# A change to a kernel

A Trainium2 kernel in Tile for eight cores. Each change is traced through the code before it is run; then its result is given, and at the end why.

## The inputs

From the reference program:

~~~python
kernel_name = 'mk_prb_d1_jaxref_r8_0222c1'
~~~

The reference program's inputs, by name, type and shape, before any split over the cores:

~~~text
L0_attn_q_input: bfloat16 [4, 512, 256]
L0_attn_Wq: bfloat16 [256, 256]
L0_attn_bq: bfloat16 [256]
L0_attn_Wk: bfloat16 [16, 256]
L0_attn_bk: bfloat16 [16]
L0_attn_Wv: bfloat16 [16, 256]
L0_attn_bv: bfloat16 [16]
L0_attn_Wo: bfloat16 [256, 256]
L0_attn_bo: bfloat16 [256]
L0_ffn_w_router: bfloat16 [256, 32]
L0_ffn_corr_bias: bfloat16 [32]
L0_ffn_gate_w: bfloat16 [32, 256, 176]
L0_ffn_up_w: bfloat16 [32, 256, 176]
L0_ffn_down_w: bfloat16 [32, 176, 256]
L0_ffn_sh_gate_w: bfloat16 [256, 352]
L0_ffn_sh_up_w: bfloat16 [256, 352]
L0_ffn_sh_down_w: bfloat16 [352, 256]
~~~

## The kernel

This version passes the check below.

~~~python
import concourse.bass as bass
import concourse.tile as tile
from concourse import mybir
from concourse.masks import make_identity
BF = mybir.dt.bfloat16
F32 = mybir.dt.float32
ALU = mybir.AluOpType
ACT = mybir.ActivationFunctionType
AX = mybir.AxisListType
T = 512
NT = 4
D = 256
E = 32
EL = 16
M = 176
NH = 8
JG = 11
JR = 2 * JG
JT = JR + 2
SAFE2 = 4900.0
ALL8 = [list(range(8))]
PE, DVE, ACTE, POOL, SP = (mybir.EngineType.PE, mybir.EngineType.DVE, mybir.EngineType.Activation, mybir.EngineType.Pool, mybir.EngineType.SP)
def input_shard_spec():
    b = ("core_a", "core_b")
    return {
        "L0_attn_q_input": (b, None, None),
        "L0_attn_Wq": ("hbm", None),
        "L0_attn_bq": ("hbm",),
        "L0_attn_Wo": (None, "hbm"),
        "L0_ffn_gate_w": ("hbm", None, None),
        "L0_ffn_up_w": ("hbm", None, None),
        "L0_ffn_down_w": ("hbm", None, None),
        "L0_ffn_sh_gate_w": (None, "hbm"),
        "L0_ffn_sh_up_w": (None, "hbm"),
        "L0_ffn_sh_down_w": ("hbm", None),
    }
def kernel(tc, ins, outs):
    nc = tc.nc
    out = outs[0]
    x_d = ins["L0_attn_q_input"]
    with (
        tc.sbuf_pool(name="const", bufs=1) as cp,
        tc.sbuf_pool(name="wts", bufs=1) as wp,
        tc.sbuf_pool(name="act", bufs=1) as ap,
        tc.sbuf_pool(name="small", bufs=1) as sp,
        tc.sbuf_pool(name="work", bufs=4) as kp,
        tc.manual_schedule(),
    ):
        ident = cp.tile([128, 128], BF, name="ident")
        make_identity(nc, ident[:])
        ones = cp.tile([128, 128], BF, name="ones")
        nc.vector.memset(ones[:], 1.0)
        bq_r = wp.tile([1, 2, 4, 32], BF, name="bq_r")
        bk_r = wp.tile([1, 4, 32], BF, name="bk_r")
        nc.vector.memset(bq_r[:], 0.0)
        nc.vector.memset(bk_r[:], 0.0)
        nc.vector.memset(bk_r[:, :, 16:17], 1.0)
        x_sb = ap.tile([128, NT, D], BF, name="x_sb")
        xr = x_d[0, :, :].rearrange("(n p) d -> p n d", p=128)
        wq_sb = wp.tile([128, D], BF, name="wq_sb")
        wkv_sb = wp.tile([32, D], BF, name="wkv_sb")
        wr = wp.tile([128, 2, E], BF, name="wr")
        gw = wp.tile([128, 2, EL, M], BF, name="gw")
        uw = wp.tile([128, 2, EL, M], BF, name="uw")
        dw = wp.tile([128, JT, D], BF, name="dw")
        cbias = wp.tile([128, E], BF, name="cbias")
        wo_sb = wp.tile([128, 2, 128], BF, name="wo_sb")
        bo_b = wp.tile([128, D], BF, name="bo_b")
        nc.sync.dma_start(out=x_sb[:, 0:2, :], in_=xr[:, 0:2, :])
        nc.scalar.dma_start(out=x_sb[:, 2:4, :], in_=xr[:, 2:4, :])
        nc.sync.dma_start(out=wq_sb[:], in_=ins["L0_attn_Wq"][:, :])
        nc.scalar.dma_start(out=wkv_sb[0:16, :], in_=ins["L0_attn_Wk"][:, :])
        nc.gpsimd.dma_start(out=wkv_sb[16:32, :], in_=ins["L0_attn_Wv"][:, :])
        nc.gpsimd.dma_start(out=bq_r[:, :, :, 0:16], in_=ins["L0_attn_bq"][:].rearrange("(o s j d) -> o (s j) d", o=1, s=2, j=4))
        nc.gpsimd.dma_start(out=bk_r[:, :, 0:16], in_=ins["L0_attn_bk"][:].unsqueeze(0).unsqueeze(0).broadcast_to([1, 4, 16]))
        nc.scalar.preload_act_table_set("natural_log_exp_and_others")
        sgw = wp.tile([128, 2, M], BF, name="sgw")
        suw = wp.tile([128, 2, M], BF, name="suw")
        bv_b = wp.tile([128, 17], BF, name="bv_b")
        def ffn_load(w, nm, g, k):
            nc.sync.dma_start(out=w[:, k, g * 8 : (g + 1) * 8, :],
                              in_=ins[nm][g * 8 : (g + 1) * 8, :, :].rearrange("e (p k) m -> k p e m", k=2)[k])
        nc.sync.dma_start(out=sgw[:], in_=ins["L0_ffn_sh_gate_w"][:, :].rearrange("(p k) m -> p k m", k=2))
        nc.sync.dma_start(out=suw[:], in_=ins["L0_ffn_sh_up_w"][:, :].rearrange("(p k) m -> p k m", k=2))
        ffn_load(gw, "L0_ffn_gate_w", 0, 0)
        nc.sync.dma_start(out=wr[:], in_=ins["L0_ffn_w_router"][:, :].rearrange("(p k) e -> p k e", k=2))
        nc.sync.dma_start(out=bv_b[:, 0:16], in_=ins["L0_attn_bv"][:].partition_broadcast(128))
        ffn_load(gw, "L0_ffn_gate_w", 0, 1)
        nc.sync.dma_start(out=cbias[:], in_=ins["L0_ffn_corr_bias"][:].partition_broadcast(128))
        ffn_load(uw, "L0_ffn_up_w", 0, 0)
        ffn_load(uw, "L0_ffn_up_w", 0, 1)
        nc.sync.dma_start(out=wo_sb[:], in_=ins["L0_attn_Wo"][:, :].rearrange("(n p) h -> p n h", p=128))
        nc.sync.dma_start(out=bo_b[:], in_=ins["L0_attn_bo"][:].partition_broadcast(128))
        for w, nm in ((gw, "L0_ffn_gate_w"), (uw, "L0_ffn_up_w")):
            for k in range(2):
                ffn_load(w, nm, 1, k)
        for g in range(2):
            nc.sync.dma_start(out=dw[:, g * JG : (g + 1) * JG, :],
                              in_=ins["L0_ffn_down_w"][g * 8 : (g + 1) * 8, :, :].rearrange("e m h -> (e m) h").rearrange("(p j) h -> p j h", j=JG))
        nc.sync.dma_start(out=dw[:, JR, :], in_=ins["L0_ffn_sh_down_w"][0:128, :])
        nc.gpsimd.memset(dw[:, JR + 1, :], 0.0)
        nc.sync.dma_start(out=dw[0:48, JR + 1, :], in_=ins["L0_ffn_sh_down_w"][128:176, :])
        wqT = wp.tile([128, 2, 2, 4, 32], BF, name="wqT")
        wkT = wp.tile([128, 2, 4, 32], BF, name="wkT")
        wvT = wp.tile([128, 2, 17], BF, name="wvT")
        eps = sp.tile([128, 1], F32, name="eps")
        nc.vector.memset(wqT[:], 0.0)
        nc.vector.memset(bv_b[:, 16:17], 1.0)
        nc.vector.memset(eps[:], 1e-5)
        nc.vector.memset(wkT[:], 0.0)
        nc.vector.memset(wvT[:], 0.0)
        kz = ap.tile([128, 4, T], BF, name="kz")
        kf = ap.tile([128, T], BF, name="kf")
        hsel = sp.tile([128, 4], BF, name="hsel")
        nc.gpsimd.memset(hsel[:], 0.0)
        for j in range(4):
            nc.gpsimd.memset(hsel[32 * j : 32 * j + 32, j : j + 1], 1.0)
        nmask = cp.tile([128, 128], F32, name="nmask")
        nc.gpsimd.memset(nmask[:], 0.0)
        nc.gpsimd.affine_select(out=nmask[:], in_=nmask[:], pattern=[[-1, 128]], base=0, channel_multiplier=1,
                                compare_op=ALU.is_gt, fill=-1e30)
        mpad = ap.tile([128, NT, 4, 32], BF, name="mpad")
        nc.gpsimd.memset(mpad[:], 0.0)
        shw = wp.tile([128, 2, 128], BF, name="shw")
        nc.gpsimd.memset(shw[:], 0.0)
        nc.gpsimd.tensor_copy(out=shw[:, :, 0:48], in_=sgw[:, :, 128:176])
        nc.gpsimd.tensor_copy(out=shw[:, :, 64:112], in_=suw[:, :, 128:176])
        pid = nc.gpsimd.partition_id()
        e_lo = (pid % 2) * EL
        stats = sp.tile([128, NT, 6], F32, name="stats")
        mv = sp.tile([128, NT, 2], F32, name="mv")
        rstd = sp.tile([128, NT], F32, name="rstd")
        xn = ap.tile([128, NT, D], BF, name="xn")
        xnT = ap.tile([128, 2, T], BF, name="xnT")
        xT = ap.tile([128, 2, T], BF, name="xT")
        qT = ap.tile([128, 2, T], BF, name="qT")
        sq = ap.tile([128, 3, T], BF, name="sq")
        v1 = ap.tile([128, NT, 17], BF, name="v1")
        woT = wp.tile([128, D], BF, name="woT")
        bcol = sp.tile([128, 3], F32, name="bcol")
        lgs = sp.tile([128, NT + 1, E], F32, name="lgs")
        flag = sp.tile([128, 1], mybir.dt.int32, name="flag")
        at = ap.tile([128, NT, 128], BF, name="at")
        hT = ap.tile([128, JT, T], BF, name="hT")
        nc.gpsimd.memset(hT[:, JR + 1, :], 0.0)
        cB = ap.tile([128, 2, T], BF, name="cB")
        mrow = sp.tile([128, NT, 4], F32, name="mrow")
        def square(eng, i, t):
            eng.tensor_tensor(out=sq[:, i, :], in0=t, in1=t, op=ALU.mult)
        with tc.psum_pool(name="ps_p", bufs=1) as pp:
            xn_ps = [pp.tile([128, 2, 2, 128], BF, name=f"xn_ps{m}", tag="ab"[m]) for m in range(2)]
            warm = pp.tile([128, T], F32, name="warm", tag="c")
            xt_ps = [pp.tile([128, 2, 2, 128], BF, name="xt_ps0", tag="d")]
            b_ps = pp.tile([128, 3], F32, name="b_ps", tag="e")
            q0 = [None, pp.tile([128, 256], F32, name="q0_ps1", tag="f")]
            xt_ps.append(pp.tile([128, 2, 2, 128], BF, name="xt_ps1", tag="g"))
            w_ps = pp.tile([128, 2, 256], BF, name="w_ps", tag="h")
            def warmup(n):
                for i in range(n):
                    nc.tensor.matmul(warm[:], lhsT=ones[:], rhs=ones[:].unsqueeze(1).broadcast_to([128, 4, 128]), start=True, stop=True)
            def xt(m):
                for n in (2 * m, 2 * m + 1):
                    for k in range(2):
                        nc.tensor.transpose(xt_ps[m][:, n % 2, k, :], x_sb[:, n, k::2], ident[:])
            def xtcopy(m):
                nc.vector.tensor_copy(
                    out=xT[:, :, m * 256 : (m + 1) * 256].rearrange("p k (n t) -> p n k t", n=2), in_=xt_ps[m][:])
            def rs(m):
                r2 = rstd[:, 2 * m : 2 * m + 2]
                nc.scalar.activation(out=r2, in_=mv[:, 2 * m : 2 * m + 2, 1], func=ACT.Ln, bias=eps[:])
                nc.scalar.activation(out=r2, in_=r2, func=ACT.Exp, scale=-0.5)
            def xnorm(m):
                for n in (2 * m, 2 * m + 1):
                    nc.vector.tensor_scalar(out=xn[:, n, :], in0=x_sb[:, n, :], scalar1=mv[:, n, 0:1], scalar2=rstd[:, n : n + 1],
                                            op0=ALU.subtract, op1=ALU.mult)
            def xnt(m):
                for n in (2 * m, 2 * m + 1):
                    for k in range(2):
                        nc.tensor.transpose(xn_ps[m][:, n % 2, k, :], xn[:, n, k::2], ident[:])
                nc.vector.tensor_copy(
                    out=xnT[:, :, m * 256 : (m + 1) * 256].rearrange("p k (n t) -> p n k t", n=2), in_=xn_ps[m][:])
            def kcopy(eng, m, t):
                o = kf[:, m * 256 : (m + 1) * 256]
                if eng is nc.scalar:
                    nc.scalar.activation(out=o, in_=t, func=ACT.Identity, bias=bcol[:, 2:3])
                else:
                    eng.tensor_scalar(out=o, in0=t, scalar1=bcol[:, 2:3], scalar2=None, op0=ALU.add)
            def qcopy(eng, s, lo, hi, t):
                if eng is nc.scalar:
                    nc.scalar.activation(out=qT[:, s, lo:hi], in_=t, func=ACT.Identity, scale=0.25, bias=bcol[:, s : s + 1])
                else:
                    eng.tensor_scalar(out=qT[:, s, lo:hi], in0=t, scalar1=0.25, scalar2=bcol[:, s : s + 1], op0=ALU.mult, op1=ALU.add)
            def proj(t, w, lo, hi):
                for k in range(2):
                    nc.tensor.matmul(t, lhsT=w[:, k].rearrange("p j d -> p (j d)"), rhs=xnT[:, k, lo:hi], start=(k == 0), stop=(k == 1))
            warmup(5)
            for m in range(2):
                for n in (2 * m, 2 * m + 1):
                    nc.vector.bn_stats(out=stats[:, n, :], in_=x_sb[:, n, :])
                for n in (2 * m, 2 * m + 1):
                    nc.vector.bn_aggr(out=mv[:, n, :], in_=stats[:, n, :])
            xt(0)
            rs(0)
            rs(1)
            warmup(1)
            for k in range(2):
                nc.tensor.transpose(w_ps[:, k, 0:128], wq_sb[:, k::2], ident[:])
                nc.tensor.transpose(w_ps[:, k, 128:160], wkv_sb[:, k::2], ident[0:32, 0:32])
            xt(1)
            xnorm(0)
            nc.vector.tensor_copy(out=wkT[:, :, :, 0:16], in_=w_ps[:, :, 128:144].unsqueeze(2).broadcast_to([128, 2, 4, 16]))
            nc.scalar.copy(out=wqT[:, :, :, :, 0:16].rearrange("p k s j d -> p k (s j) d"),
                           in_=w_ps[:, :, 0:128].rearrange("p k (a d) -> p k a d", d=16))
            nc.scalar.preload_act_table_set("exp_and_others")
            xnorm(1)
            warmup(1)
            xnt(0)
            for s in range(2):
                nc.tensor.matmul(b_ps[:, s : s + 1], lhsT=bq_r[:, s, :, :].rearrange("o j d -> o (j d)"), rhs=ones[0:1, 0:1], start=True, stop=True)
            nc.tensor.matmul(b_ps[:, 2:3], lhsT=bk_r[:].rearrange("o j d -> o (j d)"), rhs=ones[0:1, 0:1], start=True, stop=True)
            nc.vector.tensor_scalar(out=bcol[:, 0:2], in0=b_ps[:, 0:2], scalar1=0.25, scalar2=None, op0=ALU.mult)
            nc.vector.tensor_copy(out=bcol[:, 2:3], in_=b_ps[:, 2:3])
            xnt(1)
            k0_ps = pp.tile([128, 256], F32, name="k0_ps", tag="a")
            k1_ps = pp.tile([128, 256], F32, name="k1_ps", tag="c")
            q0[0] = pp.tile([128, 256], F32, name="q0_ps0", tag="e")
            proj(k0_ps[:], wkT, 0, 256)
            proj(q0[0][:], wqT[:, :, 0], 0, 256)
            proj(k1_ps[:], wkT, 256, T)
            proj(q0[1][:], wqT[:, :, 0], 256, T)
            qcopy(nc.scalar, 0, 0, 256, q0[0][:])
            qcopy(nc.scalar, 0, 256, T, q0[1][:])
            kcopy(nc.vector, 0, k0_ps[:])
            kcopy(nc.vector, 1, k1_ps[:])
            nc.vector.tensor_copy(out=wvT[:, :, 0:16], in_=w_ps[:, :, 144:160])
            xtcopy(0)
            xtcopy(1)
            square(nc.gpsimd, 0, qT[:, 0, :])
        with (
            tc.psum_pool(name="ps_st", bufs=2, reuse_waits="tile") as pst,
            tc.psum_pool(name="ps_f", bufs=3, reuse_waits="tile") as pf,
            tc.psum_pool(name="ps_o", bufs=1, reuse_waits="tile") as po,
        ):
            def ab(s, pair):
                return [[(hh, c, s, 2 * pair + hh, sb) for c, sb in cb for hh in range(2)] for cb in (((0, 0),), ((0, 1), (384, 3)))]
            UNITS = []
            for pair in range(2):
                UNITS += ab(0, pair)
                UNITS.append([(hh, s * 256, s, 2 * pair + hh, 2) for s in range(2) for hh in range(2)])
            UNITS += [ab(1, pair)[i] for i in range(2) for pair in range(2)]
            PV_AT = {5: (0, 0), 7: (0, 1), 10: (1, 0), 11: (1, 1)}
            REDO = ab(0, 0) + ab(0, 1) + [[(j // 2, j % 2 * 256, 0, j, 2) for j in range(4)]]
            REDO_PV_AT = {6: (0, 0), 7: (0, 1)}
            qTf = qT[:].rearrange("p s t -> p (s t)")
            q1 = pf.tile([128, T], F32, name="q1_ps", tag="f")
            def logits():
                t = po.tile([128, T], F32, name="lg_ps", tag="o")
                lg = t[:, 0 : (NT + 1) * E].rearrange("p (n e) -> p n e", e=E)
                v_ps = t[:, 192 : 192 + NT * 17].rearrange("p (n d) -> p n d", d=17)
                for n in range(NT):
                    for k in range(2):
                        nc.tensor.matmul(v_ps[:, n, :], lhsT=xnT[:, k, n * 128 : (n + 1) * 128], rhs=wvT[:, k, :], start=(k == 0), stop=(k == 1))
                for k in range(2):
                    nc.tensor.matmul(lg[:, NT, :], lhsT=ones[:], rhs=wr[:, k, :], start=(k == 0), stop=(k == 1))
                for n in range(NT):
                    for k in range(2):
                        nc.tensor.matmul(lg[:, n, :], lhsT=xT[:, k, n * 128 : (n + 1) * 128], rhs=wr[:, k, :], start=(k == 0), stop=(k == 1))
                nc.vector.tensor_tensor(out=v1[:], in0=v_ps, in1=bv_b[:].unsqueeze(1).broadcast_to([128, NT, 17]), op=ALU.add)
                nc.vector.tensor_copy(out=lgs[:], in_=lg)
                square(nc.vector, 1, qT[:, 1, :])
                square(nc.vector, 2, kf[:])
            def first():
                p = newp(UNITS[0])
                for lo, hi in ((0, 256), (256, T)):
                    st = pst.tile([128, 2, T], F32, name="st", tag="st")
                    for hh in range(2):
                        r = slice(32 * hh, 32 * hh + 32)
                        nc.tensor.matmul(st[:, hh, lo:hi], lhsT=kf[r, 0:128], rhs=qT[r, 0, lo:hi], start=True, stop=True, skip_group_check=True)
                    nc.scalar.activation(out=p[:, :, lo:hi], in_=st[:, :, lo:hi], func=ACT.Exp)
                    if lo == 0:
                        proj(q1[:], wqT[:, :, 1], 0, T)
                        qcopy(nc.vector, 1, 0, T, q1[:])
                mask(UNITS[0], p)
            pu = {}
            def scores(unit, reg):
                if reg is None:
                    whole = pst.tile([128, 2, T], F32, name="st", tag="st")
                    st = [whole[:, hh, :] for hh in range(2)]
                else:
                    st = [pf.tile([128, T], F32, name=f"s{hh}_ps", tag="f")[:] for hh in range(2)]
                for hh, c, s, j, sb in unit:
                    w = T - 128 * sb
                    if reg is None:
                        r = slice(32 * j, 32 * j + 32)
                        nc.tensor.matmul(st[hh][:, c : c + w], lhsT=kf[r, sb * 128 : (sb + 1) * 128], rhs=qT[r, s, sb * 128 :],
                                         start=True, stop=True, skip_group_check=True)
                    else:
                        nc.tensor.matmul(st[hh][:, c : c + w], lhsT=kz[:, j, sb * 128 : (sb + 1) * 128],
                                         rhs=qTf[:, bass.ds(reg * T + sb * 128, w)], start=True, stop=True, skip_group_check=True)
                return (whole[:], st) if reg is None else (None, st)
            def newp(unit):
                p = kp.tile([128, 2, T], BF, name="p", tag="p", bufs=8)
                for hh, c, s, j, sb in unit:
                    pu[s, j, sb] = p[:, hh, c : c + T - 128 * sb]
                return p
            def mask(unit, p):
                p = p[:].rearrange("p h (a t) -> p h a t", a=4)
                cs = sorted({c // 128 for _, c, _, _, _ in unit})
                for a in (slice(0, 4, 2),) if cs == [0, 2] else cs:
                    d = p[:, :, a, :]
                    nc.gpsimd.affine_select(out=d, in_=d, pattern=[[0, 2], [0, 2], [1, 128]] if cs == [0, 2] else [[0, 2], [1, 128]], base=0,
                                            channel_multiplier=-1, compare_op=ALU.is_gt, fill=0.0)
            def pv(s, j, o):
                for n in range(NT):
                    for sb in range(n + 1):
                        nc.tensor.matmul(o[:, j, n, :], lhsT=pu[s, j, sb][:, (n - sb) * 128 : (n - sb + 1) * 128], rhs=v1[:, sb, :],
                                         start=(sb == 0), stop=(sb == n))
            def norm(s, o):
                den = kp.tile([128, 4, NT, 1], F32, name="den")
                nc.vector.tensor_scalar(out=den[:], in0=o[:, :, :, 16:17], scalar1=1e-37, scalar2=None, op0=ALU.max)
                nc.vector.reciprocal(out=den[:], in_=den[:])
                nc.vector.tensor_tensor(out=at[:, :, bass.ds(s * 64, 64)].rearrange("p n (h d) -> p h n d", d=16), in0=o[:, :, :, 0:16],
                                        in1=den[:].broadcast_to([128, 4, NT, 16]), op=ALU.mult)
            def row_max(s):
                for n in range(NT):
                    w = (n + 1) * 128
                    nh = min(4, T // w)
                    for j in range(0, 4, nh):
                        t = po.tile([128, T], F32, name="s_ps", tag="o")
                        tv = t[:, 0 : nh * w].rearrange("p (j s) -> p j s", j=nh)
                        nc.tensor.matmul(tv, lhsT=qTf[:, bass.ds(s * T + n * 128, 128)], rhs=kz[:, j : j + nh, 0:w], start=True, stop=True)
                        nc.vector.tensor_tensor(out=tv[:, :, w - 128 : w], in0=tv[:, :, w - 128 : w],
                                                in1=nmask[:].unsqueeze(1).broadcast_to([128, nh, 128]), op=ALU.add)
                        nc.vector.tensor_reduce(out=mrow[:, n, j : j + nh], in_=tv, axis=AX.X, op=ALU.max, negate=True)
                    if n == 0:
                        nc.vector.memset(mrow[0:1, 0, :], 0.0)
                    nc.vector.tensor_copy(out=mpad[:, n, :, 16:17], in_=mrow[:, n, :].unsqueeze(2))
                t = po.tile([128, T], BF, name="mt_ps", tag="o")
                for n in range(NT):
                    nc.tensor.transpose(t[:, n * 128 : (n + 1) * 128], mpad[:, n, :, :].rearrange("p j d -> p (j d)"), ident[:])
                qs = qTf[:, bass.ds(s * T, T)]
                nc.vector.tensor_tensor(out=qs, in0=qs, in1=t[:], op=ALU.add)
            b2 = sp.tile([128, 128], BF, name="b2")
            nc.gpsimd.memset(b2[:], 0.0)
            def bound():
                qn = po.tile([128, NT, 3, 4], F32, name="qn_ps", tag="o")
                for n in range(NT):
                    for s in (0, 1):
                        nc.tensor.matmul(qn[:, n, s, :], lhsT=sq[:, s, n * 128 : (n + 1) * 128], rhs=hsel[:], start=True, stop=True)
                    nc.tensor.matmul(qn[:, n, 2, 0:1], lhsT=sq[:, 2, n * 128 : (n + 1) * 128], rhs=hsel[:, 0:1], start=True, stop=True)
                yield
                nc.vector.tensor_reduce(out=b2[:, 0:1], in_=qn[:, :, 0:2, :], axis=AX.XYZ, op=ALU.max)
                nc.vector.tensor_reduce(out=b2[:, 32:33], in_=qn[:, :, 2, 0:1], axis=AX.XY, op=ALU.max)
                yield
                br = po.tile([128, 128], F32, name="br_ps", tag="o")
                nc.tensor.matmul(br[:], lhsT=b2[:], rhs=ident[:], start=True, stop=True)
                yield
                b1 = sp.tile([128, 2], F32, name="b1")
                nc.vector.tensor_reduce(out=b1[0:33, 0:1], in_=br[0:33, :], axis=AX.X, op=ALU.max)
                nc.vector.tensor_tensor(out=b1[0:1, 1:2], in0=b1[0:1, 0:1], in1=b1[32:33, 0:1], op=ALU.mult)
                nc.vector.tensor_scalar(out=flag[0:1, :], in0=b1[0:1, 1:2], scalar1=SAFE2, scalar2=None, op0=ALU.is_le)
                yield
            r1 = sp.tile([128, NT, E], F32, name="r1")
            msk = sp.tile([128, NT, E], F32, name="msk")
            sc = sp.tile([128, NT, E], F32, name="sc")
            sfc = sp.tile([128, NT, E], F32, name="sfc")
            cmb = sp.tile([128, NT, EL], BF, name="cmb")
            def router():
                nc.gpsimd.tensor_tensor(out=r1[:], in0=lgs[:, NT, :].unsqueeze(1).broadcast_to([128, NT, E]),
                                                in1=mv[:, :, 0:1].broadcast_to([128, NT, E]), op=ALU.mult)
                nc.gpsimd.tensor_tensor(out=r1[:], in0=lgs[:, 0:NT, :], in1=r1[:], op=ALU.subtract)
                nc.gpsimd.tensor_tensor(out=r1[:], in0=r1[:], in1=rstd[:].unsqueeze(2).broadcast_to([128, NT, E]), op=ALU.mult)
                yield
                nc.scalar.activation(out=sc[:], in_=r1[:], func=ACT.Tanh, scale=0.5)
                yield
                nc.gpsimd.tensor_scalar(out=sc[:], in0=sc[:], scalar1=0.5, scalar2=0.5, op0=ALU.mult, op1=ALU.add)
                nc.gpsimd.tensor_tensor(out=sfc[:], in0=sc[:], in1=cbias[:].unsqueeze(1).broadcast_to([128, NT, E]), op=ALU.add)
                yield
                v4 = sfc[:].rearrange("p n (g a b) -> p (n g) a b", a=2, b=2)
                mx = sp.tile([128, NT * 8, 2], F32, name="mx")
                mn = sp.tile([128, NT * 8, 2], F32, name="mn")
                gs = sp.tile([128, NT * 8], F32, name="gs")
                nc.vector.tensor_tensor(out=mx[:], in0=v4[:, :, :, 0], in1=v4[:, :, :, 1], op=ALU.max)
                nc.vector.tensor_tensor(out=mn[:], in0=v4[:, :, :, 0], in1=v4[:, :, :, 1], op=ALU.min)
                nc.vector.tensor_tensor(out=mn[:], in0=mx[:], in1=mn[:], op=ALU.add)
                nc.vector.tensor_tensor(out=gs[:], in0=mx[:, :, 0], in1=mx[:, :, 1], op=ALU.add)
                nc.vector.tensor_tensor(out=mn[:, :, 0], in0=mn[:, :, 0], in1=mn[:, :, 1], op=ALU.max)
                nc.vector.tensor_tensor(out=gs[:], in0=gs[:], in1=mn[:, :, 0], op=ALU.max)
                yield
                t8 = sp.tile([128, NT, 8], F32, name="t8")
                for n in range(NT):
                    nc.vector.max(out=t8[:, n, :], in_=gs[:, n * 8 : (n + 1) * 8])
                pen = sp.tile([128, NT, 8], F32, name="pen")
                gs3 = gs[:].rearrange("p (n g) -> p n g", g=8)
                nc.vector.tensor_tensor(out=pen[:], in0=gs3, in1=t8[:, :, 3:4].broadcast_to([128, NT, 8]), op=ALU.is_lt)
                yield
                nc.vector.scalar_tensor_tensor(
                    out=msk[:].rearrange("p n (g a) -> p (n g) a", a=4),
                    in0=pen[:].rearrange("p n g -> p (n g)").unsqueeze(2).broadcast_to([128, NT * 8, 4]), scalar=-1e30,
                    in1=sfc[:].rearrange("p n (g a) -> p (n g) a", a=4), op0=ALU.mult, op1=ALU.add)
                t8b = sp.tile([128, NT, 8], F32, name="t8b")
                for n in range(NT):
                    nc.vector.max(out=t8b[:, n, :], in_=msk[:, n, :])
                nc.vector.tensor_tensor(out=msk[:], in0=msk[:], in1=t8b[:, :, 5:6].broadcast_to([128, NT, E]), op=ALU.is_ge)
                yield
            def cols(w, jt, k):
                if jt < JR:
                    g, j = divmod(jt, JG)
                    return w[:, k, g * 8 : (g + 1) * 8, :].rearrange("p e m -> p (e m)")[:, j::JG]
                return (sgw if w is gw else suw)[:, k, 0:128]
            def gate_up(jt, wide=False):
                if wide:
                    st = pst.tile([128, 2, T], F32, name="st", tag="st")
                g = st[:, 0, :] if wide else pf.tile([128, T], F32, name="g_ps", tag="f")[:]
                if jt == JT - 1:
                    for k in range(2):
                        nc.tensor.matmul(g, lhsT=shw[:, k, :], rhs=xnT[:, k, :], start=(k == 0), stop=(k == 1))
                    yield g[0:48, :]
                    yield g[0:48, :], g[64:112, :]
                    return
                for k in range(2):
                    nc.tensor.matmul(g, lhsT=cols(gw, jt, k), rhs=xnT[:, k, :], start=(k == 0), stop=(k == 1))
                yield g
                u = st[:, 1, :] if wide else pf.tile([128, T], F32, name="u_ps", tag="f")[:]
                for k in range(2):
                    nc.tensor.matmul(u, lhsT=cols(uw, jt, k), rhs=xnT[:, k, :], start=(k == 0), stop=(k == 1))
                yield g, u
            def early_tanh(jt, g):
                r = 128 if jt < JT - 1 else 48
                e = kp.tile([128, T], F32, name="eg", tag="eg", bufs=2)
                nc.scalar.activation(out=e[0:r, :], in_=g, func=ACT.Tanh, scale=0.5)
                return e[0:r, :]
            def early_half(jt, e, g):
                nc.vector.scalar_tensor_tensor(out=e, in0=e, scalar=1.0, in1=g, op0=ALU.add, op1=ALU.mult)
            def early_mul(jt, e, u):
                r = 128 if jt < JT - 1 else 48
                nc.vector.scalar_tensor_tensor(out=hT[0:r, jt, :], in0=e, scalar=0.5, in1=u, op0=ALU.mult, op1=ALU.mult)
            def attend(units, pv_at, fill=None, reg=None):
                for u in range(len(units) + 3):
                    if u == 0 and reg is None:
                        first()
                    elif u < len(units):
                        whole, st = scores(units[u], reg)
                        p = newp(units[u])
                        if reg is None:
                            nc.scalar.activation(out=p[:], in_=whole, func=ACT.Exp)
                        else:
                            for hh in range(2):
                                nc.scalar.activation(out=p[:, hh, :], in_=st[hh], func=ACT.Exp)
                        mask(units[u], p)
                    if u in pv_at:
                        s, pair = pv_at[u]
                        if pair == 0:
                            o = po.tile([128, 4, NT, 17], F32, name="o_ps", tag="o")
                        for hh in range(2):
                            pv(s, 2 * pair + hh, o)
                        if pair == 1:
                            norm(s if reg is None else reg, o)
                    if fill:
                        fill(u)
            gens, th, rt, bd = {}, {}, router(), bound()
            def gate(jt, *between):
                gens[jt] = gate_up(jt)
                g = next(gens[jt])
                for step in between:
                    next(step)
                th[jt] = early_tanh(jt, g)
                early_half(jt, th[jt], g)
            def up(jt, *between):
                u = next(gens[jt])[1]
                for step in between:
                    next(step)
                early_mul(jt, th[jt], u)
            ahead = {}
            def rows_gate(jt):
                ahead[jt] = gate_up(jt, wide=jt % 3 != 2)
                next(ahead[jt])
            def rows_up(jt):
                ahead[jt] = next(ahead[jt])
            def rows_pe(jt):
                rows_gate(jt)
                rows_up(jt)
            def rows_post(jt):
                g, u = ahead.pop(jt)
                sg = kp.tile([128, T], BF, name="sg")
                nc.scalar.activation(out=sg[:], in_=g, func=ACT.Silu)
                nc.vector.tensor_tensor(out=hT[:, jt, :], in0=u, in1=sg[:], op=ALU.mult)
            STEPS = {
                1: (logits, lambda: gate(JR), lambda: next(rt)),
                2: (lambda: up(JR, bd, bd),),
                3: (lambda: gate(JR + 1, bd, bd), lambda: up(JR + 1)),
                4: (lambda: next(rt), lambda: next(rt), lambda: gate(0)),
                5: (lambda: up(0), lambda: next(rt)),
                6: (lambda: gate(1),),
                7: (lambda: up(1), lambda: next(rt), lambda: rows_gate(2), lambda: next(rt)),
                9: (lambda: rows_up(2), lambda: rows_pe(3), lambda: nc.scalar.preload_act_table_set("silu_and_others")),
                11: (lambda: rows_post(2),),
            }
            def fill(u):
                for step in STEPS.get(u, ()):
                    step()
            attend(UNITS, PV_AT, fill)
            rows_pe(4)
            safe = nc.values_load(flag[0:1, 0:1], engines=(PE, DVE, ACTE, POOL, SP), min_val=0, max_val=1)
            with tc.If(safe < 1, preferred_fallthrough_block=True):
                nc.vector.memset(kz[:], 0.0)
                for j in range(4):
                    r = slice(32 * j, 32 * j + 32)
                    nc.vector.tensor_copy(out=kz[r, j, :], in_=kf[r, :])
                with tc.For_i(0, 2) as s:
                    row_max(s)
                    attend(REDO, REDO_PV_AT, reg=s)
                nc.scalar.preload_act_table_set("silu_and_others")
            xb = ap.tile([128, NT, D], F32, name="xb")
            cx = sp.tile([128, NT, EL, 16], BF, name="cx")
            nc.gpsimd.tensor_tensor(out=cmb[:], in0=msk[:, :, bass.ds(e_lo, EL)], in1=sc[:, :, bass.ds(e_lo, EL)], op=ALU.mult)
            nc.gpsimd.tensor_copy(out=cx[:], in_=cmb[:].unsqueeze(3).broadcast_to([128, NT, EL, 16]))
            for n in range(NT):
                nc.gpsimd.tensor_tensor(out=xb[:, n, :], in0=x_sb[:, n, :], in1=bo_b[:], op=ALU.add)
            atT = ap.tile([128, NT, 128], BF, name="atT")
            fin = ap.tile([128, NT, 4, D], BF, name="fin")
            out_r = out[:, :, :].rearrange("b (n p) d -> n p b d", p=128)
            def weigh(j0, j1, n):
                ts = slice(n * 128, (n + 1) * 128)
                nc.vector.tensor_tensor(out=hT[:, j0:j1, ts], in0=hT[:, j0:j1, ts],
                                        in1=cB[:, j0 // JG, ts].unsqueeze(1).broadcast_to([128, j1 - j0, 128]), op=ALU.mult)
            WEIGH = {15: (0, 6), 16: (6, JG), 18: (JG, 17), 20: (17, 19), 21: (19, 22)}
            for jt in range(3, JR):
                if jt not in ahead:
                    rows_pe(jt)
                rows_post(jt)
                if jt == 5:
                    t = po.tile([128, D], BF, name="tpo", tag="o")
                    for k in range(2):
                        nc.tensor.transpose(t[:, k * 128 : (k + 1) * 128], wo_sb[:, k, :], ident[:])
                    nc.scalar.copy(out=woT[:], in_=t[:])
                if jt in (9, 10):
                    t = po.tile([128, T], BF, name="cb_ps", tag="o")
                    for n in range(NT):
                        nc.tensor.transpose(t[:, n * 128 : (n + 1) * 128],
                                            cx[:, n, (jt - 9) * 8 : (jt - 8) * 8, :].rearrange("p e r -> p (e r)"), ident[:])
                    nc.scalar.copy(out=cB[:, jt - 9, :], in_=t[:])
                if jt == 6:
                    t = po.tile([128, T], BF, name="at_ps", tag="o")
                    for n in range(NT):
                        nc.tensor.transpose(t[:, n * 128 : (n + 1) * 128], at[:, n, :], ident[:])
                    nc.scalar.copy(out=atT[:].rearrange("p n t -> p (n t)"), in_=t[:])
                if jt in WEIGH:
                    weigh(*WEIGH[jt], 0)
            CH = ((0, 0, D), (1, 0, D), (2, 0, D), (3, 0, 144), (3, 144, 64), (3, 208, 48))
            every = [ap.tile([128, 8, w], BF, name=f"every{i}") for i, (_, _, w) in enumerate(CH)]
            with tc.collective(replica_groups=ALL8, shared_outs=[e[:] for e in every], sems=len(CH)) as cc:
                def finish(i):
                    n, c, w = CH[i]
                    cc.wait_inc(cc.sems[i], 16, acquire=[every[i][:]])
                    ev = every[i][:].rearrange("p (b two) d -> p b two d", two=2)
                    for h, q in ((1, nc.scalar), (0, nc.sync)):
                        b = slice(2 * h, 2 * h + 2)
                        nc.vector.tensor_tensor(out=fin[:, n, b, c : c + w], in0=ev[:, b, 0, :], in1=ev[:, b, 1, :], op=ALU.add)
                        if c + w == D:
                            q.dma_start(out=out_r[n][:, b, :], in_=fin[:, n, b, :])
                for i, (n, c, w) in enumerate(CH):
                    ts = slice(n * 128, (n + 1) * 128)
                    cs = slice(c, c + w)
                    y = pf.tile([128, w], F32, name="y_ps", tag="f")
                    nc.tensor.matmul(y[:], lhsT=atT[:, n, :], rhs=woT[:, cs], start=True, stop=False)
                    for m, jt in enumerate((JR, JR + 1, *range(JR))):
                        nc.tensor.matmul(y[:], lhsT=hT[:, jt, ts], rhs=dw[:, jt, cs], start=False, stop=(m == JT - 1))
                    if i < 2:
                        for m in ((1,), (2, 3))[i]:
                            weigh(0, JG, m)
                            weigh(JG, JR, m)
                    po_sb = ap.tile([128, w], BF, name=f"po_sb{i}")
                    nc.vector.scalar_tensor_tensor(out=po_sb[:], in0=xb[:, n, cs], scalar=0.5, in1=y[:], op0=ALU.mult, op1=ALU.add)
                    cc.remote_dma_broadcast_einops(every[i][:], po_sb[:], remote_sem=cc.sems[i], repeat="R p f -> S p R f")
                    if i in (1, 3):
                        finish(i // 2)
                for i in range(2, len(CH)):
                    finish(i)
~~~

## The check

Each version is built for the chip and then run in the instruction-level simulator with its race detector on. The run must end, and the outputs must be finite and agree with the reference within bounds. A version can fail by a data race, a semaphore race, a deadlock, NaN or inf, wrong values, a read of memory that it has not written, or a refusal by the build. The simulator fills memory that was never written with NaN and refuses most reads of bytes that still belong to an earlier tile. Tile gives a tile its slot at its first write; tiles of one tag take their slots in the order in which the code first writes them, while other ready work may be reordered; a deadlock over slots is found when the kernel is built.

## Change 1, to the kernel above

~~~diff
--- before.py
+++ after.py
@@ -287,7 +287,7 @@
                     whole = pst.tile([128, 2, T], F32, name="st", tag="st")
                     st = [whole[:, hh, :] for hh in range(2)]
                 else:
-                    st = [pf.tile([128, T], F32, name=f"s{hh}_ps", tag="f")[:] for hh in range(2)]
+                    st = [t[:] for t in again]
                 for hh, c, s, j, sb in unit:
                     w = T - 128 * sb
                     if reg is None:
@@ -409,9 +409,9 @@
                     return w[:, k, g * 8 : (g + 1) * 8, :].rearrange("p e m -> p (e m)")[:, j::JG]
                 return (sgw if w is gw else suw)[:, k, 0:128]
             def gate_up(jt, wide=False):
-                if wide:
+                if wide and jt != 3:
                     st = pst.tile([128, 2, T], F32, name="st", tag="st")
-                g = st[:, 0, :] if wide else pf.tile([128, T], F32, name="g_ps", tag="f")[:]
+                g = st[:, 0, :] if wide and jt != 3 else pf.tile([128, T], F32, name="g_ps", tag="f")[:]
                 if jt == JT - 1:
                     for k in range(2):
                         nc.tensor.matmul(g, lhsT=shw[:, k, :], rhs=xnT[:, k, :], start=(k == 0), stop=(k == 1))
@@ -421,6 +421,8 @@
                 for k in range(2):
                     nc.tensor.matmul(g, lhsT=cols(gw, jt, k), rhs=xnT[:, k, :], start=(k == 0), stop=(k == 1))
                 yield g
+                if jt == 3:
+                    st = pst.tile([128, 2, T], F32, name="st", tag="st")
                 u = st[:, 1, :] if wide else pf.tile([128, T], F32, name="u_ps", tag="f")[:]
                 for k in range(2):
                     nc.tensor.matmul(u, lhsT=cols(uw, jt, k), rhs=xnT[:, k, :], start=(k == 0), stop=(k == 1))
@@ -493,7 +495,7 @@
                 5: (lambda: up(0), lambda: next(rt)),
                 6: (lambda: gate(1),),
                 7: (lambda: up(1), lambda: next(rt), lambda: rows_gate(2), lambda: next(rt)),
-                9: (lambda: rows_up(2), lambda: rows_pe(3), lambda: nc.scalar.preload_act_table_set("silu_and_others")),
+                9: (lambda: rows_up(2), lambda: rows_gate(3), lambda: rows_up(3), lambda: nc.scalar.preload_act_table_set("silu_and_others")),
                 11: (lambda: rows_post(2),),
             }
             def fill(u):
@@ -501,6 +503,7 @@
                     step()
             attend(UNITS, PV_AT, fill)
             rows_pe(4)
+            again = [pf.tile([128, T], F32, name=f"s{hh}_ps", tag="f") for hh in range(2)]
             safe = nc.values_load(flag[0:1, 0:1], engines=(PE, DVE, ACTE, POOL, SP), min_val=0, max_val=1)
             with tc.If(safe < 1, preferred_fallthrough_block=True):
                 nc.vector.memset(kz[:], 0.0)
~~~

### Trace

1. Hunks in order. (a) In `scores`, the branch with `reg` set takes `st` from a list `again` and no longer makes two `pf` tiles per unit. (b) In `gate_up`, `jt == 3` no longer makes its `pst` tile first; its gate half goes to a `pf` tile, tag "f". (c) After the gate yield, `jt == 3` makes the `pst` tile "st", and `u = st[:, 1, :]`. (d) `STEPS[9]` spells `rows_pe(3)` as `rows_gate(3)` and `rows_up(3)`. (e) `again`, two `pf` tiles [128, 512] F32, is made before `values_load`.

2. Names first. `again` is a local of `kernel`, read as a free variable in `scores`. Calls with `reg is None` never evaluate it. The only call with `reg` set is `attend(REDO, REDO_PV_AT, reg=s)`, which comes after the assignment. `st[hh][:, c : c + w]` slices `t[:]`, the same form as before.

3. Is `st` bound for every `jt`? For jt=3, `wide = 3 % 3 != 2` is True. `g` takes the `pf` arm, `st` is bound after the yield, and `u` reads `st[:, 1, :]`. For jt=4, `wide` is True and `jt != 3`, so the old route holds. For jt=2, 5, 8 both halves are in `pf`. The early rows call with `wide=False` and jt of 22, 23, 0, 1. No unbound name appears.

4. Tag "f", three slots, by order of first write: q1 s0, g22 s1, u22 s2, g23 s0 (the last row makes only one), g0 s1, u0 s2, g1 s0, u1 s1, g2 s2, u2 s0, then the new g3 s1. g3 needs u1 gone. u1 is last read by `early_mul(1)`, issued in `up(1)` at u=7, two units before g3 at u=9. That DVE work depends on PE and ACT instructions issued at u=7 or earlier, so PE's wait points backwards.

5. Next come `again[0]` s2 and `again[1]` s0. They follow g2 and u2, whose readers are Silu and the multiply in `rows_post(2)` at u=11, before the If. g3 stays live in s1 across the branch until `rows_post(3)`. Does the branch need a third slot? REDO has five units, and the old code could rotate through three slots, but the new code uses only the two fixed tiles. Two slots are needed and two are free, so g3 starves nobody.

6. Tag "st", two slots of two banks. UNITS holds 10 units, 0 to 9. At u=9, `scores(units[9])` and its Exp come before `fill(9)`. st3 then replaces unit 8's tile, and st4 in `rows_pe(4)` replaces unit 9's; both are read by Exps already issued. The next "st" is at jt=6, after `rows_post(3)` and `rows_post(4)`. u3's later creation keeps st3 before st4.

7. Contents of `again` in the loop. Unit 0: sb=0, w=512, columns 0:512 in both halves. Unit 1: w=384 at 0, then sb=3, w=128 at 384, together 512. Unit 4: sb=2, w=256 at c=0 and 256. Every Exp over `st[hh]` therefore reads columns freshly written in the same unit, and no NaN or stale score can enter.

8. Reuse of one tile over units: unit 1's matmul into `again[0]` must follow unit 0's Exp. This is a WAR on one tile, which Tile tracks with its semaphores. Exp of unit 0 waits only on its own matmuls, so there is no cycle. From trip s=0 to s=1, the default loop back edge drains and barriers all engines.

9. Could a tile created outside the If but first written inside be lost or misplaced? The slot is given at the first write, inside the loop, and no other "f" tile is written between. After the branch g3 keeps s1 until `rows_post(3)`, and g5 and u5 take the two slots that `again` leaves. If the branch is skipped, u5 still has the `rows_post(2)` reads before it in ACT's and DVE's program order, and Tile owns these waits. How the builder prices a slot held over a loop is not in the printed lines.

10. Operands: Silu reads g3 from PSUM. The multiply has one PSUM input, `u`, and SBUF `sg`, which meets the Trainium skill's PSUM limit of one PSUM tensor input per VectorE instruction. Each matmul output is 512 fp32, one bank. Banks: 4 + 3 + 1 = 8, unchanged. g3 and u3 lie in different banks, each with its own start/stop pair, so neither group's `first_mm` clears the other.

11. Weighing: no wrong order, missing write or slot cycle was found. The riskiest new access is the first write of `again` inside the loop while g3 holds a slot. The line that closes it is `11: (lambda: rows_post(2),)`, which frees the two slots before the branch. The forecast is a pass, with residual risk in the builder's handling of a slot taken inside a loop.

Verdict before the run: it passes the check (chance of passing: 77 in 100).

### Result

The version passed the check.

## Why change 1 passed

A near version deadlocked:

~~~text
concourse.bass_interp.DeadlockException: Deadlock detected!
Tile s0_ps_704 (needed by I-631, BassTileConditionalBlock from kernel.py::507) is waiting for a slot of tag 'f' of pool 'ps_f' (bufs=3); only 1 of that tag's slots is held (by g_ps_557), but this control-flow block can't start until as many are free as its body uses.
If the tiles on a line above must be live at the same time, raise bufs= for their tag or give some of them another tag.
Core 0, ins I-800, InstTensorTensor from kernel.py::518 deadlocked waiting for instruction I-631, BassTileConditionalBlock from kernel.py::507 to start in instruction I-800
[cut]
~~~

From that version to this one:

~~~diff
--- before.py
+++ after.py
@@ -288,5 +288,5 @@
                     st = [whole[:, hh, :] for hh in range(2)]
                 else:
-                    st = [pf.tile([128, T], F32, name=f"s{hh}_ps", tag="f")[:] for hh in range(2)]
+                    st = [t[:] for t in again]
                 for hh, c, s, j, sb in unit:
                     w = T - 128 * sb
@@ -504,4 +504,5 @@
             attend(UNITS, PV_AT, fill)
             rows_pe(4)
+            again = [pf.tile([128, T], F32, name=f"s{hh}_ps", tag="f") for hh in range(2)]
             safe = nc.values_load(flag[0:1, 0:1], engines=(PE, DVE, ACTE, POOL, SP), min_val=0, max_val=1)
             with tc.If(safe < 1, preferred_fallthrough_block=True):
~~~

The weak place is the row held across the branch. g of row 3 occupies one "f" slot of `ps_f` (`bufs=3`) until `rows_post(3)`, which the code writes after `with tc.If(safe < 1`. The branch body must therefore manage with two.

It does, because `again = [pf.tile(...) for hh in range(2)]` makes just two tiles and `st = [t[:] for t in again]` reuses them for all five REDO units. Row 2's g and u have given up the other two slots at `rows_post(2)`, at u=11. Reuse is ordered unit by unit, and each unit rewrites all 512 columns before its Exp.

The near version made a fresh pair inside `scores` for every unit: ten requests per trip, rotating over the tag's slots. The message states the deciding rule: the block "can't start until as many are free as its body uses", while one slot "is held (by g_ps_557)", likely row 3's gate. Three slots being wanted is inferred, since two were free and did not suffice. That gate's release lies behind the block, so the block could not start. I-800, an InstTensorTensor, is listed as waiting for the block.

On a chip. No chip run of this version is shown, and a pass in the simulator leaves that open.

The trace in hindsight. The forecast was right. Step 5 decided it: "Two slots are needed and two are free". Step 8 has false words: "Exp of unit 0 waits only on its own matmuls". That Exp also writes `p` from `newp`, tag "p", `bufs=8`; it is the eleventh such tile, so it also needs the slot of an earlier tile and that tile's `pv` readers. Those are issued by u=11, so no cycle follows. The slot sequences of steps 4, 5 and 6 recount correctly. Step 9 left open how the builder counts slots taken inside the loop; the near version's message states the rule, and the pass settles that two slots suffice here.

To carry over. When a tile is kept live across a control-flow block, count the slots of its tag that the block's body uses and compare with those still free. A rotating allocation inside the body can need every slot, where tiles made once before the block need only their own number.
